# A change to a kernel

A Trainium2 kernel in Tile. Each change is traced through the code before it is run; then its result is given, and at the end why.

## The inputs

The reference program's inputs, by name, type and shape:

~~~text
x: float32 [8, 256, 1024]
ctx_4096: float32 [8, 256, 1024]
L0_attn_w_qkv: float32 [1024, 1536]
L0_attn_w_o: float32 [1024, 1024]
L0_xattn_Wq: float32 [1024, 1024]
L0_xattn_bq: float32 [1024]
L0_xattn_Wk: float32 [1024, 1024]
L0_xattn_bk: float32 [1024]
L0_ffn_qweight: int32 [8, 1024, 32]
L0_ffn_lut4: float32 [1024, 16]
L0_ffn_lut8: float32 [1024, 256]
L0_ffn_bias: float32 [1024]
~~~

## The kernel

This version passes the check below. Parts that the changes do not touch are left out, as marked.

~~~python
from contextlib import ExitStack
import concourse.bass as bass
import concourse.tile as tile
from concourse import mybir
from concourse.bass import ts
from concourse.masks import make_identity
from concourse._compat import with_exitstack
F32 = mybir.dt.float32
BF16 = mybir.dt.bfloat16
I32 = mybir.dt.int32
AF = mybir.ActivationFunctionType
ALU = mybir.AluOpType
AX = mybir.AxisListType
PSUM = bass.MemoryType.PSUM
P = 128
B, S, D = 8, 256, 1024
NT = B * S // P
KC = D // P
NST = S // P
HD = 32
NKV = 8
EPS = 1e-5
EST_T = 64.0
NEG = -3.0e38
ROPE_THETA = 10000.0
def run(steps):
    for _ in steps:
        pass
@with_exitstack
def decoder_layer(
# ... lines 31 to 36 left out
    w_q: bass.AP,
    w_kv: bass.AP,
    w_o: bass.AP,
    wq: bass.AP,
    wk: bass.AP,
    wk_t: bass.AP,
    bq: bass.AP,
    bk: bass.AP,
    qweight: bass.AP,
    lut4: bass.AP,
    lut8: bass.AP,
    f_bias: bass.AP,
    rope: bass.AP,
    bit: bass.AP,
    out: bass.AP,
):
    nc = tc.nc
    const = ctx.enter_context(tc.tile_pool(name="const", bufs=1))
    small = ctx.enter_context(tc.tile_pool(name="small", bufs=4))
    dram = ctx.enter_context(tc.tile_pool(name="dram", bufs=1, space=bass.MemoryType.DRAM))
    p_tp = ctx.enter_context(tc.tile_pool(name="p_tp", bufs=2, space=PSUM))
    def bank(pool, tag, bufs=None):
        return pool.tile([P, 512], F32, tag=tag, name=tag, bufs=bufs)
    ident = const.tile([P, P], F32, name="ident")
    make_identity(nc, ident)
    eps = const.tile([P, 1], F32, name="eps")
    nc.vector.memset(eps, EPS)
    ones = const.tile([P, 1], F32, name="ones")
    nc.vector.memset(ones, 1.0)
    causal = const.tile([P, S], F32, name="causal")
    nc.gpsimd.memset(causal, 0.0)
    nc.gpsimd.affine_select(
        out=causal,
        in_=causal,
        compare_op=ALU.is_ge,
        fill=NEG,
        base=P,
        pattern=[[-1, S]],
        channel_multiplier=1,
    )
# ... lines 77 to 83 stand in the diff
    k_d = [dram.tile([P, 2, S], F32, name=f"k_d{b}") for b in range(B)]
    v_d = [dram.tile([P, NST, NKV * HD], F32, name=f"v_d{b}") for b in range(B)]
    h1_d = [dram.tile([P, D], F32, name=f"h1_d{t}") for t in range(NT)]
    h2_d = [dram.tile([P, D], F32, name=f"h2_d{t}") for t in range(NT)]
    def left_side(eng, a11, a12, a21, a22, s1, s2, s3, s4):
        eng.tensor_tensor(s1, a21, a22, ALU.add)
        eng.tensor_tensor(s2, s1, a11, ALU.subtract)
        eng.tensor_tensor(s3, a11, a21, ALU.subtract)
        eng.tensor_tensor(s4, a12, s2, ALU.subtract)
        return [None, a11, a12, s4, a22, s1, s2, s3]
    def right_side(eng, b11, b12, b21, b22, t1, t2, t3, t4):
        eng.tensor_tensor(t1, b12, b11, ALU.subtract)
        eng.tensor_tensor(t2, b22, t1, ALU.subtract)
# ... lines 97 to 110 stand in the diff
        yield
        zb = bank(pool, "z")
        product(5, zb, True)
        put(1, 1, zb)
        yield
        product(7, xb, False)
        add(1, 1, xb)
        yield
        product(3, zb, False)
        add(0, 1, zb)
        yield
        product(4, xb, False)
        put(1, 0, xb)
        yield
    def token_rows(a, w, n=512):
        def product(i, ps, start):
            for k in range(4):
                nc.tensor.matmul(
                    ps[:, :n],
                    lhsT=a[i][:, k, :],
                    rhs=w[i][:, k, :],
                    start=start and k == 0,
                    stop=k == 3,
                    skip_group_check=not start,
                )
        return product
    def weight_rows(w, t):
        def product(i, ps, start):
            for d in range(4):
                for k in range(4):
                    nc.tensor.matmul(
                        ps[:, ts(d, P)],
                        lhsT=w[i][:, k, ts(d, P)],
                        rhs=t[i][:, k, :],
                        start=start and d == 0 and k == 0,
                        stop=k == 3,
                        skip_group_check=True,
                    )
        return product
    def quads(pool, src, tag, width=512):
        t = [pool.tile([P, 4, width], F32, name=f"{tag}{i}", tag=f"{tag}{i}") for i in range(7)]
# ... lines 152 to 160 stand in the diff
        sums = (s[:, 0], s[:, 1], t[:, 1, low], s[:, 2])
        if side is left_side:
            return side(nc.gpsimd, t[:, 0, low], t[:, 0, high], t[:, 1, low], t[:, 1, high], *sums)
        return side(nc.gpsimd, t[:, 0, low], t[:, 1, low], t[:, 0, high], t[:, 1, high], *sums)
    def transpose_rows(dst, srcs):
        for i, half in ((i, half) for i in range(len(srcs)) for half in range(2)):
            ps = bank(p_tp, "tp")
            for q in range(4):
                nc.tensor.transpose(ps[:, ts(q, P)], srcs[i][:, ts(4 * half + q, P)], ident)
            to = dst[:, i, 4 * half : 4 * half + 4, :].rearrange("p k s -> p (k s)")
            if half:
                nc.vector.tensor_copy(to, ps)
            else:
                nc.scalar.copy(to, ps)
    def layernorm(tiles):
        n = len(tiles)
        mv = small.tile([P, n, 2], F32, tag="mv", name="mv")
        for i, t in enumerate(tiles):
            st = small.tile([P, 2, 6], F32, tag="st", name="st")
            for half in range(2):
                nc.vector.bn_stats(st[:, half, :], t[:, ts(half, 512)])
            nc.vector.bn_aggr(mv[:, i, :], st.rearrange("p a b -> p (a b)"))
        sd = small.tile([P, n], F32, tag="sd", name="sd")
        nc.scalar.activation(sd, mv[:, :, 1], AF.Sqrt, bias=eps)
        rs = small.tile([P, n], F32, tag="rs", name="rs")
        nc.vector.reciprocal(rs, sd)
        for i, t in enumerate(tiles):
# ... lines 188 to 296 stand in the diff
        n = HD * 4 * jn
        pairs = acc[:, :n].rearrange("p (r j i two) -> p r j i two", r=4, j=jn, two=2)
        order = "p (j r i two) -> p r j i two" if jn == 4 else "p (r j i two) -> p r j i two"
        ra = f_pool.tile([P, 512], F32, tag="ra", name="ra")
        rb = f_pool.tile([P, 512], F32, tag="rb", name="rb")
        pa, pb = (t[:, :n].rearrange(order, r=4, j=jn, two=2) for t in (ra, rb))
        cos, nsin, sin = (
            cs[:, st : st + 1, None, ts(i, 16)].to_broadcast([P, 4, jn, 16]) for i in range(3)
        )
        nc.vector.tensor_tensor(pa[..., 0], pairs[..., 0], cos, ALU.mult)
        nc.vector.tensor_tensor(pa[..., 1], pairs[..., 1], cos, ALU.mult)
# ... lines 308 to 320 stand in the diff
        q_t = [f_pool.tile([P, 4, S], F32, tag=f"q_t{jb}", name="q_t", bufs=1) for jb in range(2)]
        acc = {}
        def put_q(st, half, ps):
            acc[st, half] = f_pool.tile([P, 512], F32, tag="acc", name="acc", bufs=4)
            nc.scalar.copy(acc[st, half], ps)
            if (st, half) == (1, 0):
                finish_q(st, half)
        def add_q(st, half, ps):
            nc.vector.tensor_tensor(acc[st, half], ps, acc[st, half], ALU.add)
            finish_q(st, half)
        def finish_q(st, half):
            rotate(acc[st, half], st, 4, q_t[half][:, :, ts(st, P)])
        def put_kv(st, half, ps):
            n = NKV * HD
            if half:
                nc.scalar.copy(v[:, st, :], ps[:, :n])
                return
            acc[st] = f_pool.tile([P, 512], F32, tag="acc", name="acc", bufs=4)
            nc.scalar.copy(acc[st][:, :n], ps[:, :n])
            if st == 1:
                rotate(acc[st], st, 2, k_t[:, :, ts(st, P)])
        def add_kv(st, half, ps):
            n = NKV * HD
            to = v[:, st, :] if half else acc[st][:, :n]
            nc.vector.tensor_tensor(to, ps[:, :n], to, ALU.add)
# ... lines 346 to 469 stand in the diff
            to = tiles[st][:, ts(half, 512)]
            nc.vector.tensor_tensor(to, ps, to, ALU.add)
        yield from winograd(p2, token_rows(a, w2), add, add)
        layernorm(tiles)
# ... lines 474 to 510 stand in the diff
            bias = wkq[:, 4 * dh : 4 * dh + 4, None].to_broadcast([P, 4, P])
            nc.vector.tensor_tensor(to, ps.rearrange("p (d s) -> p d s", d=4), bias, ALU.add)
# ... lines 513 to 519 stand in the diff
        scale = 1.0 / D**0.5
        q2 = q2s.pop(b)
        softs[b] = []
        for st in range(NST):
            ps = bank(p3, "sc", 1)
            for d in range(KC):
                nc.tensor.matmul(
                    ps[:, :S],
                    lhsT=q2[:, d, ts(st, P)],
                    rhs=ct_b[:, d, :],
                    start=(d == 0),
                    stop=(d == KC - 1),
                )
            uh = c_pool.tile([P, D], BF16, tag="junk", name="uh")
            own = small.tile([P, 1], F32, tag="own", name="own")
            nc.vector.tensor_tensor_reduce(
                uh, h[b][st], u_bc, 1.0, bqk, op0=ALU.mult, op1=ALU.add, accum_out=own
            )
            nm = small.tile([P, 1], F32, tag="nm2", name="nm2")
            nc.vector.tensor_reduce(nm, ps[:, :S], AX.X, ALU.max)
            nc.vector.tensor_tensor(nm, nm, own, ALU.add)
            nc.vector.tensor_tensor(nm, own, nm, ALU.subtract)
            nc.vector.tensor_scalar(nm, nm, scale, None, ALU.mult)
            pr = c_pool.tile([P, S], F32, tag="pr2", name="pr2", bufs=2)
            sm = small.tile([P, 1], F32, tag="sm2", name="sm2")
            nc.scalar.activation(pr, ps[:, :S], AF.Exp, bias=nm, scale=scale, accum_out=sm)
            rsum = small.tile([P, 1], F32, tag="rs2", name="rs2")
            nc.vector.reciprocal(rsum, sm)
            softs[b].append((pr, rsum))
    def values(b):
        c_b = c_pool.tile([P, NST, D], F32, tag="c_b", name="c_b")
        nc.sync.dma_start(c_b, c[b].rearrange("(c p) d -> p c d", p=P))
        tiles = h[b]
        for st, (pr, rsum) in enumerate(softs.pop(b)):
            tp = bank(p_tp, "tp")
            for q in range(NST):
                nc.tensor.transpose(tp[:, ts(q, P)], pr[:, ts(q, P)], ident)
# ... lines 557 to 563 stand in the diff
                        lhsT=pt[:, ts(q, P)],
                        rhs=c_b[:, q, ts(half, 512)],
                        start=(q == 0),
                        stop=(q == NST - 1),
                    )
                to = tiles[st][:, ts(half, 512)]
                nc.vector.scalar_tensor_tensor(to, ps, rsum, to, op0=ALU.mult, op1=ALU.add)
        layernorm(tiles)
        for st in range(NST):
            nc.sync.dma_start(h2_d[NST * b + st], tiles[st])
    def feed_forward(b):
        tiles = h.pop(b)
        h_t = c_pool.tile([P, NST, KC, P], F32, tag="h_t2", name="h_t2")
        transpose_rows(h_t, tiles)
        a = token_sides(left_side, c_pool, "sf", h_t)
        for st, t in enumerate(tiles):
            sq = c_pool.tile([P, D], BF16, tag="junk", name="sq")
            i = NST * b + st
            nc.scalar.activation(sq, t, AF.Square, accum_out=norms[:, i : i + 1])
            nc.gpsimd.tensor_tensor(t, t, bias_bc, ALU.add)
# ... lines 584 to 594 stand in the diff
        for n, _ in enumerate(q_project(i) if i < B else range(4)):
# ... lines 596 to 602 stand in the diff
            run(feed_forward(i - 1))
    s3_stack.close()
    late = ctx.enter_context(tc.tile_pool(name="late", bufs=1))
    p4 = ctx.enter_context(tc.tile_pool(name="p4", bufs=2, space=PSUM))
    high = late.tile([P, NT], I32, name="high")
    nc.vector.tensor_scalar(high, norms, EST_T * EST_T, None, ALU.is_gt)
    most = late.tile([P, 1], F32, name="most")
    nc.vector.tensor_reduce(most, high, AX.X, ALU.max)
    ps = bank(p4, "mm")
    nc.tensor.matmul(ps[:1, :1], lhsT=most, rhs=ones, start=True, stop=True)
    count = late.tile([1, 1], I32, name="count")
    nc.vector.tensor_copy(count, ps[:1, :1])
    found = nc.values_load(count[:1, :1], min_val=0, max_val=P)
    with tc.If(found > 0):
        with tc.tile_pool(name="d", bufs=1, side="right") as d_pool:
            bits_h = d_pool.tile([P, 32], I32, name="bits_h")
            nc.sync.dma_start(bits_h, bit)
# ... lines 620 to 632 stand in the diff
                h_t = d_pool.tile([P, 1, KC, P], F32, tag="h_t", name="h_t")
                transpose_rows(h_t, [hh])
                nc.vector.tensor_tensor(hh, hh, bias_h, ALU.add)
                for half in range(2):
                    ps = bank(p4, "mm")
                    for k in range(KC):
                        nc.tensor.matmul(
                            ps,
                            lhsT=h_t[:, 0, k, :],
                            rhs=wh[k][:, ts(half, 512)],
                            start=(k == 0),
                            stop=(k == KC - 1),
                        )
                    to = hh[:, ts(half, 512)]
                    nc.vector.tensor_tensor(to, ps, to, ALU.add)
                layernorm([hh])
                y = d_pool.tile([P, D], F32, tag="y", name="y")
                nc.sync.dma_start(y, out[ts(t, P), :])
                nc.vector.copy_predicated(y, high[:, t : t + 1].to_broadcast([P, D]), hh)
                nc.sync.dma_start(out[ts(t, P), :], y)
def _rope_table(np):
    inv_freq = (1.0 / ROPE_THETA ** (np.arange(0, HD, 2, dtype=np.float32) / np.float32(HD))).astype(
        np.float32
    )
    angles = np.arange(S, dtype=np.float32)[:, None] * inv_freq[None, :]
    cos, sin = np.cos(angles), np.sin(angles)
    return np.concatenate([cos, -sin, sin], axis=1).astype(np.float32)
def kernel(**inputs):
    import numpy as np
    import concourse.bacc as bacc
    from concourse.bass_utils import run_bass_kernel_spmd
    given = {k: np.asarray(v) for k, v in inputs.items()}
    x, c = given["x"], given["ctx_4096"]
    bit = np.left_shift(np.uint32(1), np.arange(32, dtype=np.uint32)).view(np.int32)
    w_qkv = given["L0_attn_w_qkv"]
    w_o = given["L0_attn_w_o"].reshape(2, 4, 4, HD, D).transpose(0, 2, 1, 3, 4).reshape(D, D)
    wk = given["L0_xattn_Wk"]
    wk_bk = np.concatenate([wk, given["L0_xattn_bk"][:, None], np.zeros((D, 1), np.float32)], axis=1)
    def blocks(w):
        return w.reshape(2, 4, P, 2, -1).transpose(0, 3, 2, 1, 4)
    def pieces(w, n, width):
        return w.reshape(KC, P, n, width).transpose(2, 1, 0, 3)
    arrays = {
# ... lines 676 to 692 left out
        "bit": np.tile(bit, (P, 1)),
# ... lines 694 to 705 left out
~~~

## The check

Each version is built for the chip and then run in the instruction-level simulator with its race detector on. The run must end, and the outputs must be finite and agree with the reference within bounds. A version can fail by a data race, a semaphore race, a deadlock, NaN or inf, wrong values, a read of memory that it has not written, or a refusal by the build. The simulator fills memory that was never written with NaN and refuses most reads of bytes that still belong to an earlier tile. Tile gives a tile its slot at its first write; tiles of one tag take their slots in the order in which the code first writes them, while other ready work may be reordered; a deadlock over slots is found when the kernel is built.

## Change 1, to the kernel above

~~~diff
--- before.py
+++ after.py
@@ -77,7 +77,8 @@
     bqk = const.tile([P, 1], F32, name="bqk")
     wkq = const.tile([P, KC], F32, name="wkq")
     norms = const.tile([P, NT], F32, name="norms")
-    m_d = dram.tile([2, 2, P, 4, 512], F32, name="m_d")
+    m_d = dram.tile([KC, P, D + 2], F32, name="m_d")
+    wr_d = dram.tile([KC, P, D], F32, name="wr_d")
     wf_d = dram.tile([2, 2, P, 4, 512], F32, name="wf_d")
     u_d = dram.tile([D], F32, name="u_d")
     q_d = [dram.tile([2, P, 4, S], F32, name=f"q_d{b}") for b in range(B)]
@@ -97,14 +98,14 @@
         eng.tensor_tensor(t3, b22, b12, ALU.subtract)
         eng.tensor_tensor(t4, b21, t2, ALU.subtract)
         return [None, b11, b21, b22, t4, t1, t2, t3]
-    def winograd(pool, product, put, add):
-        xb = bank(pool, "x")
+    def winograd(pool, product, put, add, xbufs=None):
+        xb = bank(pool, "x", xbufs)
         product(1, xb, True)
         put(0, 0, xb)
         yield
-        yb = bank(pool, "y")
-        product(2, yb, True)
-        add(0, 0, yb)
+        zb = bank(pool, "z")
+        product(2, zb, True)
+        add(0, 0, zb)
         yield
         product(6, xb, False)
         put(0, 1, xb)
@@ -152,9 +153,9 @@
         for i in (0, 2, 1, 3):
             nc.sync.dma_start(t[i], src[i // 2, i % 2])
         return t
-    def right_quads(pool, src, tag, width=512):
+    def right_quads(eng, pool, src, tag, width=512):
         b11, b12, b21, b22, t1, t2, t4 = quads(pool, src, tag, width)
-        return right_side(nc.gpsimd, b11, b12, b21, b22, t1, t2, b12, t4)
+        return right_side(eng, b11, b12, b21, b22, t1, t2, b12, t4)
     def token_sides(side, pool, tag, t):
         s = pool.tile([P, 3, 4, P], F32, tag=tag, name=tag, bufs=1)
         low, high = slice(0, 4), slice(4, 8)
@@ -188,109 +189,119 @@
             nc.vector.tensor_scalar(
                 t, t, mv[:, i, 0:1], rs[:, i : i + 1], op0=ALU.subtract, op1=ALU.mult
             )
-    def dequant(pool, bits, planes, lut, width, put):
+    def dequant(pool, bits, planes, lut, width, bufs):
         leaves = 1 << (planes - 1)
         words = width // 32
         for oi in range(KC):
-            qw = pool.tile([P, planes, D // 32], I32, tag="qw", name="qw")
+            qw = pool.tile([P, planes, D // 32], I32, tag="qw", name="qw", bufs=bufs)
             nc.sync.dma_start(qw, qweight[:planes, ts(oi, P), :].rearrange("b o w -> o b w"))
-            lt = pool.tile([P, leaves, 2], F32, tag="lt", name="lt")
+            lt = pool.tile([P, leaves, 2], F32, tag="lt", name="lt", bufs=bufs)
             nc.sync.dma_start(lt, lut[ts(oi, P), :].rearrange("o (k two) -> o k two", two=2))
-            for i0 in range(0, D, 512):
-                row = pool.tile([P, 512], F32, tag="row", name="row")
-                for i in range(i0, i0 + 512, width):
-                    m = pool.tile([P, planes, words, 32], I32, tag="m", name="m", bufs=1)
-                    nc.vector.tensor_tensor(
-                        m,
-                        qw[:, :, i // 32 : i // 32 + words, None].to_broadcast([P, planes, words, 32]),
-                        bits[:, None, None, :].to_broadcast([P, planes, words, 32]),
-                        ALU.bitwise_and,
+            for i in range(0, D, width):
+                m = pool.tile([P, planes, words, 32], I32, tag="m", name="m")
+                nc.vector.tensor_tensor(
+                    m,
+                    qw[:, :, i // 32 : i // 32 + words, None].to_broadcast([P, planes, words, 32]),
+                    bits[:, None, None, :].to_broadcast([P, planes, words, 32]),
+                    ALU.bitwise_and,
+                )
+                m3 = m.rearrange("p b w s -> p b (w s)")
+                t = pool.tile([P, leaves, width], F32, tag="t", name="t", bufs=bufs)
+                nc.scalar.copy(t, lt[:, :, 0:1].to_broadcast([P, leaves, width]))
+                nc.vector.copy_predicated(
+                    t,
+                    m3[:, 0:1, :].to_broadcast([P, leaves, width]),
+                    lt[:, :, 1:2].to_broadcast([P, leaves, width]),
+                )
+                for lev in range(1, planes):
+                    step = 1 << lev
+                    n = leaves // step
+                    nc.vector.copy_predicated(
+                        t[:, 0::step, :],
+                        m3[:, lev : lev + 1, :].to_broadcast([P, n, width]),
+                        t[:, step // 2 :: step, :],
                     )
-                    m3 = m.rearrange("p b w s -> p b (w s)")
-                    t = pool.tile([P, leaves, width], F32, tag="t", name="t", bufs=1)
-                    nc.any.tensor_copy(t, lt[:, :, 0:1].to_broadcast([P, leaves, width]))
-                    nc.vector.copy_predicated(
-                        t,
-                        m3[:, 0:1, :].to_broadcast([P, leaves, width]),
-                        lt[:, :, 1:2].to_broadcast([P, leaves, width]),
-                    )
-                    for lev in range(1, planes):
-                        step = 1 << lev
-                        n = leaves // step
-                        nc.vector.copy_predicated(
-                            t[:, 0::step, :],
-                            m3[:, lev : lev + 1, :].to_broadcast([P, n, width]),
-                            t[:, step // 2 :: step, :],
-                        )
-                    nc.any.tensor_copy(row[:, i - i0 : i - i0 + width], t[:, 0, :])
-                    yield
-                put(oi, row, i0)
+                nc.sync.dma_start(wr_d[oi, :, i : i + width], t[:, 0, :])
                 yield
-    s1_stack = ExitStack()
-    dq = s1_stack.enter_context(tc.tile_pool(name="dq", bufs=1))
-    bits = dq.tile([P, 32], I32, name="bits")
-    def keep_low(oi, row, i0):
-        tp = bank(p_tp, "tp")
-        for q in range(4):
-            nc.tensor.transpose(tp[:, ts(q, P)], row[:, ts(q, P)], ident)
-        stage = dq.tile([P, 4, P], F32, tag="stage", name="stage")
-        nc.scalar.copy(stage.rearrange("p q o -> p (q o)"), tp)
-        nc.gpsimd.dma_start(wf_d[i0 // 512, oi // 4, :, :, ts(oi % 4, P)], stage)
-    low = dequant(dq, bits, 4, lut4, 64, keep_low)
-    def low_steps(n):
-        for _ in range(n):
-            next(low, None)
-    p1 = s1_stack.enter_context(tc.tile_pool(name="p1", bufs=1, space=PSUM))
+    def transpose_weights(pool, oi, put):
+        row = pool.tile([P, D], F32, tag="row", name="row")
+        nc.sync.dma_start(row, wr_d[oi])
+        for half in range(2):
+            tp = bank(p_tp, "tp")
+            for q in range(4):
+                nc.tensor.transpose(tp[:, ts(q, P)], row[:, ts(4 * half + q, P)], ident)
+            put(tp, half)
+    m_stack = ExitStack()
+    m_pool = m_stack.enter_context(tc.tile_pool(name="m", bufs=1))
     third = (D + 2) // 3
-    with tc.tile_pool(name="m", bufs=2, side="right") as m_pool:
-        wq_0 = m_pool.tile([P, KC, P], F32, tag="wq", name="wq")
-        nc.sync.dma_start(wq_0, wq[0])
-        wks = []
+    def weight_product():
+        bq_bc = m_pool.tile([P, D], F32, name="bq_bc")
+        nc.sync.dma_start(bq_bc, bq.partition_broadcast(P))
+        wide = m_pool.tile([P, D], F32, tag="wide", name="wide")
+        nc.sync.dma_start(wide, bk.partition_broadcast(P))
+        nc.vector.tensor_tensor_reduce(
+            wide, wide, bq_bc, 1.0, 0.0, op0=ALU.mult, op1=ALU.add, accum_out=bqk
+        )
         for n in range(3):
-            t = m_pool.tile([P, KC, third], F32, tag=f"wk{n}", name="wk", bufs=1)
-            nc.sync.dma_start(t, wk[n])
-            wks.append(t)
-        nc.sync.dma_start(bits, bit)
-        bq_bc = m_pool.tile([P, D], F32, name="bq_bc", bufs=1)
-        nc.sync.dma_start(bq_bc, bq.partition_broadcast(P))
-        bk_bc = m_pool.tile([P, D], F32, tag="wide", name="bk_bc")
-        nc.sync.dma_start(bk_bc, bk.partition_broadcast(P))
-        nc.vector.tensor_tensor_reduce(
-            bk_bc, bk_bc, bq_bc, 1.0, 0.0, op0=ALU.mult, op1=ALU.add, accum_out=bqk
-        )
-        w_pool = s1_stack.enter_context(tc.tile_pool(name="wa", bufs=1))
-        for i in range(KC):
-            wq_i = wq_0
-            if i:
-                wq_i = m_pool.tile([P, KC, P], F32, tag="wq", name="wq")
+            wk_n = m_pool.tile([P, KC, third], F32, tag="wk", name="wk", bufs=2)
+            nc.sync.dma_start(wk_n, wk[n])
+            for i in range(KC):
+                wq_i = m_pool.tile([P, KC, P], F32, tag="wq", name="wq", bufs=2)
                 nc.sync.dma_start(wq_i, wq[i])
-            m = m_pool.tile([P, D + 2], F32, tag="m", name="m")
-            for n in range(3):
-                ps = bank(p1, "mm", 2)[:, :third]
+                yield
+                ps = bank(p2, "z")[:, :third]
                 for k in range(KC):
                     nc.tensor.matmul(
                         ps,
                         lhsT=wq_i[:, k, :],
-                        rhs=wks[n][:, k, :],
+                        rhs=wk_n[:, k, :],
                         start=(k == 0),
                         stop=(k == KC - 1),
                     )
-                nc.scalar.copy(m[:, ts(n, third)], ps)
-                low_steps(2)
-            nc.sync.dma_start(
-                m_d[i // 4, :, :, i % 4, :].rearrange("n p c -> p n c"),
-                m[:, :D].rearrange("p (n c) -> p n c", n=2),
-            )
-            nc.sync.dma_start(u_d[ts(i, P)].rearrange("(p o) -> p o", o=1), m[:, D : D + 1])
-            wide = m_pool.tile([P, D], F32, tag="wide", name="wide")
-            nc.sync.dma_start(wide, wk_t[ts(i, P), :])
-            nc.vector.tensor_tensor_reduce(
-                wide, wide, bq_bc, 1.0, 0.0, op0=ALU.mult, op1=ALU.add, accum_out=wkq[:, i : i + 1]
-            )
-            if i == 0:
-                w1q = right_quads(w_pool, w_q, "wq")
-                w1kv = right_quads(w_pool, w_kv, "wkv", NKV * HD)
+                m = m_pool.tile([P, third], F32, tag="m", name="m", bufs=2)
+                nc.scalar.copy(m, ps)
+                nc.sync.dma_start(m_d[i, :, ts(n, third)], m)
+                if n == 2:
+                    u = D - 2 * third
+                    nc.sync.dma_start(u_d[ts(i, P)].rearrange("(p o) -> p o", o=1), m[:, u : u + 1])
+                    wide = m_pool.tile([P, D], F32, tag="wide", name="wide")
+                    nc.sync.dma_start(wide, wk_t[ts(i, P), :])
+                    nc.vector.tensor_tensor_reduce(
+                        wide, wide, bq_bc, 1.0, 0.0, op0=ALU.mult, op1=ALU.add,
+                        accum_out=wkq[:, i : i + 1],
+                    )
+    dq = m_stack.enter_context(tc.tile_pool(name="dq", bufs=1))
+    bits = dq.tile([P, 32], I32, name="bits")
+    low = dequant(dq, bits, 4, lut4, 128, 2)
+    def low_steps(n):
+        for _ in range(n):
+            next(low, None)
+    def low_transposes(oi):
+        def put(tp, half):
+            stage = dq.tile([P, 4, P], F32, tag="stage", name="stage")
+            nc.scalar.copy(stage.rearrange("p q o -> p (q o)"), tp)
+            nc.sync.dma_start(wf_d[half, oi // 4, :, :, ts(oi % 4, P)], stage)
+        transpose_weights(dq, oi, put)
+    s1_stack = ExitStack()
+    p1 = s1_stack.enter_context(tc.tile_pool(name="p1", bufs=2, space=PSUM))
+    w_pool = s1_stack.enter_context(tc.tile_pool(name="wa", bufs=1, side="right"))
     f_pool = s1_stack.enter_context(tc.tile_pool(name="f", bufs=2, side="right"))
+    def tokens_of(b):
+        xt = f_pool.tile([P, NST, KC, P], F32, tag="xt", name="xt")
+        for st, half in ((0, 0), (0, 1), (1, 1), (1, 0)):
+            low_high = slice(4 * half, 4 * half + 4)
+            nc.sync.dma_start(xt[:, st, low_high], x_t[b, :, st, low_high])
+            if b == 0 and st == 0:
+                nc.sync.dma_start(raw_q[2 * half], w_q[half, 0])
+        return xt
+    raw_q = [w_pool.tile([P, 4, 512], F32, name=f"wq{i}") for i in range(7)]
+    xt_0 = tokens_of(0)
+    nc.sync.dma_start(raw_q[1], w_q[0, 1])
+    nc.sync.dma_start(raw_q[3], w_q[1, 1])
+    b11, b12, b21, b22, t1, t2, t4 = raw_q
+    w1q = right_side(nc.vector, b11, b12, b21, b22, t1, t2, b12, t4)
+    w1kv = right_quads(nc.vector, w_pool, w_kv, "wkv", NKV * HD)
+    nc.sync.dma_start(bits, bit)
     cs = f_pool.tile([P, NST, 48], F32, name="cs", bufs=1)
     nc.sync.dma_start(cs, rope.rearrange("(s p) a -> p s a", p=P))
     def rotate(acc, st, jn, to):
@@ -308,13 +319,16 @@
         nc.vector.tensor_tensor(pb[..., 0], pairs[..., 1], nsin, ALU.mult)
         nc.vector.tensor_tensor(pb[..., 1], pairs[..., 0], sin, ALU.mult)
         nc.gpsimd.tensor_tensor(ra[:, :n], ra[:, :n], rb[:, :n], ALU.add)
-        tp = bank(p_tp, "tp")
-        for j in range(jn):
-            nc.tensor.transpose(tp[:, ts(j, P)], ra[:, ts(j, P)], ident)
-        nc.scalar.copy(to, tp[:, :n].rearrange("p (j s) -> p j s", j=jn))
+        def turn():
+            tp = bank(p_tp, "tp")
+            for j in range(jn):
+                nc.tensor.transpose(tp[:, ts(j, P)], ra[:, ts(j, P)], ident)
+            tp = tp[:, :n].rearrange("p (j s) -> p j s", j=jn)
+            nc.scalar.mul(to, tp, 1.0 / HD**0.5 if jn == 4 else 1.0)
+        later.append(turn)
+    later = []
     def front(b):
-        xt = f_pool.tile([P, NST, KC, P], F32, tag="xt", name="xt")
-        nc.sync.dma_start(xt, x_t[b])
+        xt = tokens_of(b) if b else xt_0
         a = token_sides(left_side, f_pool, "sx", xt)
         k_t = f_pool.tile([P, 2, S], F32, tag="k_t", name="k_t", bufs=1)
         v = f_pool.tile([P, NST, NKV * HD], F32, tag="v", name="v", bufs=1)
@@ -346,124 +360,129 @@
             if not half:
                 rotate(acc[st], st, 2, k_t[:, :, ts(st, P)])
         yield from winograd(p1, token_rows(a, w1q), put_q, add_q)
-        for jb in range(2):
-            nc.sync.dma_start(q_d[b][jb], q_t[jb])
+        def keep_q():
+            for jb in range(2):
+                nc.sync.dma_start(q_d[b][jb], q_t[jb])
+        later.append(keep_q)
         yield from winograd(p1, token_rows(a, w1kv, NKV * HD), put_kv, add_kv)
-        nc.sync.dma_start(k_d[b], k_t)
-        nc.sync.dma_start(v_d[b], v)
+        def keep_kv():
+            nc.sync.dma_start(k_d[b], k_t)
+            nc.sync.dma_start(v_d[b], v)
+        later.append(keep_kv)
+    n = 0
+    due = []
     for b in range(B):
         for _ in front(b):
-            low_steps(1)
-    run(low)
+            for f in due:
+                f()
+            due, later[:] = later[:], []
+            n += 1
+            if n % 3 == 0:
+                low_steps(1)
+    for f in due + later:
+        f()
     s1_stack.close()
-    w_pool = ctx.enter_context(tc.tile_pool(name="w", bufs=1))
-    m_pool = ctx.enter_context(tc.tile_pool(name="mq", bufs=1))
+    w_pool = ctx.enter_context(tc.tile_pool(name="w", bufs=1, side="right"))
+    o_stack = ExitStack()
+    p2 = o_stack.enter_context(tc.tile_pool(name="p2", bufs=1, space=PSUM))
+    o_pool = o_stack.enter_context(tc.tile_pool(name="o", bufs=2, side="right"))
     a_stack = ExitStack()
-    p2 = a_stack.enter_context(tc.tile_pool(name="p2", bufs=1, space=PSUM))
     a_pool = a_stack.enter_context(tc.tile_pool(name="a", bufs=2, side="right"))
-    h_pool = a_stack.enter_context(tc.tile_pool(name="ha", bufs=4, side="right"))
-    k_diags = []
-    for i in range(2):
-        kd = a_pool.tile([P, 2, 4, S], F32, tag=f"kd{i}", name="kd", bufs=1)
-        nc.gpsimd.memset(kd, 0.0)
-        k_diags.append(kd)
+    fetched = {}
     def fetch_qkv(b):
-        q_t = [a_pool.tile([P, 4, S], F32, tag="q_t", name="q_t", bufs=3) for _ in range(2)]
+        k_t = a_pool.tile([P, 2, S], F32, tag="k_t", name="k_t")
+        nc.sync.dma_start(k_t, k_d[b])
+        q_t = []
+        for jb in range(2):
+            t = a_pool.tile([P, 4, S], F32, tag="q_t", name="q_t", bufs=3)
+            nc.sync.dma_start(t, q_d[b][jb])
+            q_t.append(t)
         v = a_pool.tile([P, NST, NKV * HD], F32, tag="v", name="v")
-        k_diag = k_diags[b % 2]
-        nc.sync.dma_start(q_t[0], q_d[b][0])
-        for r in range(4):
-            rows = slice(HD * r, HD * r + HD)
-            nc.sync.dma_start(k_diag[rows, :, r, :], k_d[b][rows])
         nc.sync.dma_start(v, v_d[b])
-        nc.sync.dma_start(q_t[1], q_d[b][1])
-        return q_t, k_diag, v
-    fetched = {0: fetch_qkv(0)}
-    w2 = right_quads(w_pool, w_o, "w")
-    def softmax_block(q_t, k_diag, jb, j, st, r0, nr, pt):
-        scale = 1.0 / HD**0.5
-        nk = P * (st + 1)
-        ps = bank(p2, "sc", 2)
-        nc.tensor.matmul(
-            ps,
-            lhsT=q_t[jb][:, j, ts(st, P)],
-            rhs=k_diag[:, jb, r0 : r0 + nr, :nk],
-            start=True,
-            stop=True,
-        )
-        pr = a_pool.tile([P, 512], F32, tag="pr", name="pr", bufs=4)
-        pr3 = pr.rearrange("p (h t) -> p h t", h=nr)
-        nc.vector.tensor_tensor(
-            pr3,
-            ps.rearrange("p (h t) -> p h t", h=nr),
-            causal[:, None, S - nk :].to_broadcast([P, nr, nk]),
-            ALU.add,
-        )
-        nm = small.tile([P, nr], F32, tag="nm", name="nm")
-        nc.vector.tensor_reduce(nm, pr3, AX.X, ALU.max)
-        nc.vector.tensor_scalar(nm, nm, -scale, None, ALU.mult)
-        sums = small.tile([P, nr], F32, tag="sums", name="sums")
-        for i in range(nr):
-            nc.scalar.activation(
-                pr3[:, i, :],
-                pr3[:, i, :],
-                AF.Exp,
-                bias=nm[:, i : i + 1],
-                scale=scale,
-                accum_out=sums[:, i : i + 1],
-            )
-        rsum = small.tile([P, nr], F32, tag="rsum", name="rsum")
-        nc.vector.reciprocal(rsum, sums)
-        nc.gpsimd.tensor_tensor(
-            pr3, pr3, rsum[:, :, None].to_broadcast([P, nr, nk]), ALU.mult
-        )
-        tp = bank(p_tp, "tp")
-        for q in range(4):
-            nc.tensor.transpose(tp[:, ts(q, P)], pr[:, ts(q, P)], ident)
-        to = pt[:, : st + 1, r0 : r0 + nr, :]
-        src = tp.rearrange("p (r k s) -> p k r s", r=nr, k=st + 1)
-        if st:
-            nc.scalar.copy(to, src)
-        else:
-            nc.vector.tensor_copy(to, src)
+        fetched[b] = q_t, k_t, v
+    fetch_qkv(0)
+    w2 = right_quads(nc.gpsimd, w_pool, w_o, "w")
     o_ts = {}
-    def attend(b, between):
-        q_t, k_diag, v = fetched.pop(b)
-        if b + 1 < B:
-            fetched[b + 1] = fetch_qkv(b + 1)
-        o_t = a_pool.tile([P, NST, KC, P], F32, tag="o_t", name="o_t")
-        o_ts[b] = o_t
-        for jb in range(2):
-            for st in range(NST):
-                pv = bank(p2, "pv", 1)
-                for j0 in range(0, 4, 2):
-                    pts = []
-                    for j in range(j0, j0 + 2):
-                        pt = a_pool.tile([P, NST, 4, P], F32, tag="pt", name="pt", bufs=4)
-                        for r0, nr in ((0, 2), (2, 2)) if st else ((0, 4),):
-                            softmax_block(q_t, k_diag, jb, j, st, r0, nr, pt)
-                        pts.append(pt)
-                    for j, pt in zip(range(j0, j0 + 2), pts):
-                        for kt in range(st + 1):
-                            for r in range(4):
-                                nc.tensor.matmul(
-                                    pv[HD * r : HD * r + HD, ts(j, P)],
-                                    lhsT=v[:, kt, ts(4 * jb + r, HD)],
-                                    rhs=pt[:, kt, r, :],
-                                    start=(kt == 0),
-                                    stop=(kt == st),
-                                    tile_position=(0, HD * r),
-                                )
-                    next(between, None)
-                nc.scalar.copy(
-                    o_t[:, st, 4 * jb : 4 * jb + 4, :].rearrange("p k s -> p (k s)"), pv
+    class Visit:
+        def __init__(self, b, jb, st, j0, nj):
+            self.b, self.jb, self.st, self.j0, self.nj = b, jb, st, j0, nj
+            self.nk = P * (st + 1)
+        def scores(self):
+            q_t, k_t, self.v = fetched[self.b]
+            self.ps = [p2.tile([P, 2, 512], F32, tag=f"sc{i}", name="sc") for i in range(2)]
+            for j in range(self.nj):
+                for r in range(4):
+                    rows = slice(HD * r, HD * r + HD)
+                    nc.tensor.matmul(
+                        self.ps[r // 2][:, r % 2, j * self.nk : (j + 1) * self.nk],
+                        lhsT=q_t[self.jb][rows, self.j0 + j, ts(self.st, P)],
+                        rhs=k_t[rows, self.jb, : self.nk],
+                        start=True,
+                        stop=True,
+                    )
+        def softmax(self):
+            n, nk = 2 * self.nj, self.nk
+            self.pr = []
+            for half in range(2):
+                pr = a_pool.tile([P, n, nk], F32, tag="pr", name="pr", bufs=4)
+                nc.vector.tensor_tensor(
+                    pr,
+                    self.ps[half].rearrange("p r (j t) -> p (r j) t", t=nk),
+                    causal[:, None, S - nk :].to_broadcast([P, n, nk]),
+                    ALU.add,
                 )
-        run(between)
+                nm = small.tile([P, n], F32, tag="nm", name="nm")
+                nc.vector.tensor_reduce(nm, pr, AX.X, ALU.max, negate=True)
+                sums = small.tile([P, n], F32, tag="sums", name="sums")
+                for i in range(n):
+                    nc.scalar.activation(
+                        pr[:, i, :],
+                        pr[:, i, :],
+                        AF.Exp,
+                        bias=nm[:, i : i + 1],
+                        accum_out=sums[:, i : i + 1],
+                    )
+                rsum = small.tile([P, n], F32, tag="rsum", name="rsum")
+                nc.vector.reciprocal(rsum, sums)
+                nc.gpsimd.tensor_tensor(
+                    pr, pr, rsum[:, :, None].to_broadcast([P, n, nk]), ALU.mult
+                )
+                self.pr.append(pr)
+        def turn(self, half):
+            st, nj = self.st, self.nj
+            if half == 0:
+                self.pt = a_pool.tile([P, st + 1, 4, nj, P], F32, tag="pt", name="pt")
+            blocks = self.pr[half].rearrange("p n (k s) -> p (n k) s", s=P)
+            for i in range(2):
+                tp = bank(p_tp, "tp")
+                for q in range(4):
+                    nc.tensor.transpose(tp[:, ts(q, P)], blocks[:, 4 * i + q, :], ident)
+                to = self.pt[:, :, 2 * half + i, :, :]
+                src = tp.rearrange("p (j k s) -> p k j s", j=nj, k=st + 1)
+                if st:
+                    nc.scalar.copy(to, src)
+                else:
+                    nc.vector.tensor_copy(to, src)
+        def values(self):
+            b, st, nj = self.b, self.st, self.nj
+            pv = bank(p_tp, "tp")[:, : nj * P]
+            for kt in range(st + 1):
+                for r in range(4):
+                    nc.tensor.matmul(
+                        pv[HD * r : HD * r + HD, :],
+                        lhsT=self.v[:, kt, ts(4 * self.jb + r, HD)],
+                        rhs=self.pt[:, kt, r, :, :],
+                        start=(kt == 0),
+                        stop=(kt == st),
+                        tile_position=(0, HD * r),
+                    )
+            j = 4 * self.jb + self.j0
+            nc.scalar.copy(o_ts[b][:, st, j : j + nj, :].rearrange("p k s -> p (k s)"), pv)
     def project(b):
-        a = token_sides(left_side, a_pool, "so", o_ts.pop(b))
+        a = token_sides(left_side, o_pool, "so", o_ts.pop(b))
         tiles = []
         for st in range(NST):
-            t = h_pool.tile([P, D], F32, tag="h", name="h")
+            t = o_pool.tile([P, D], F32, tag="h", name="h", bufs=4)
             nc.sync.dma_start(t, x[ts(NST * b + st, P), :])
             tiles.append(t)
         def add(st, half, ps):
@@ -474,37 +493,104 @@
         for st in range(NST):
             nc.sync.dma_start(h1_d[NST * b + st], tiles[st])
         yield
-    for b in range(B):
-        attend(b, project(b - 1) if b else iter(()))
-    run(project(B - 1))
-    a11, a12, a21, a22 = (m_pool.tile([P, 4, 512], F32, name=f"m{i}") for i in range(4))
-    for t, src in ((a11, m_d[0, 0]), (a12, m_d[1, 0]), (a21, m_d[0, 1]), (a22, m_d[1, 1])):
-        nc.sync.dma_start(t, src)
+    product = weight_product()
+    def products(n):
+        for _ in range(n):
+            next(product, None)
+            yield
+    def weights_turned(n):
+        for _ in range(n):
+            low_transposes(turned[0])
+            turned[0] += 1
+            yield
+    turned = [0]
+    mw = []
+    def cross_weights():
+        m_stack.close()
+        pool = ctx.enter_context(tc.tile_pool(name="mq", bufs=1))
+        quad = {}
+        for kh, dh in ((0, 0), (0, 1), (1, 1), (1, 0)):
+            quad[dh, kh] = t = pool.tile([P, 4, 512], F32, name=f"m{dh}{kh}")
+            nc.sync.dma_start(
+                t, m_d[4 * kh : 4 * kh + 4, :, ts(dh, 512)].rearrange("k p c -> p k c")
+            )
+        sums = [pool.tile([P, 4, 512], F32, name=f"ms{i}") for i in range(3)]
+        a21 = quad[1, 0]
+        mw.extend(
+            left_side(
+                nc.gpsimd, quad[0, 0], quad[0, 1], a21, quad[1, 1], sums[0], sums[1], a21, sums[2]
+            )
+        )
+    ROUNDS = [(jb, *r) for jb in range(2) for r in ((0, 0, 4), (1, 0, 2), (1, 2, 2))]
+    visits = [Visit(b, *r) for b in range(B) for r in ROUNDS]
+    EACH = len(ROUNDS)
+    LAG = 2
+    todo = iter(())
+    left, portions = 0, 1
+    def fill():
+        nonlocal left, portions
+        n = -(-left // portions)
+        for _ in range(n):
+            next(todo, None)
+        left, portions = left - n, portions - 1
+    def chain(*its):
+        for it in its:
+            yield from it
+    todo, left, portions = products(12), 12, 2 * (EACH + LAG)
+    for k in range(len(visits) + LAG):
+        b = k // EACH
+        if k < len(visits):
+            if k % EACH == 0:
+                o_ts[b] = o_pool.tile([P, NST, KC, P], F32, tag="o_t", name="o_t")
+            visits[k].scores()
+        if k >= LAG:
+            visits[k - LAG].values()
+        if k >= EACH and k % EACH == LAG:
+            run(todo)
+            parts, left = [project(b - 1)], 8
+            if b <= 4:
+                parts.append(products(3 if b < 4 else 4))
+                left += 3 if b < 4 else 4
+            if 3 <= b <= 5:
+                parts.append(weights_turned(3 if b < 5 else 2))
+                left += 3 if b < 5 else 2
+            todo, portions = chain(*parts), 2 * EACH
+            if b == 3:
+                assert next(low, None) is None
+            if b == 6:
+                cross_weights()
+        if k < len(visits):
+            visits[k].softmax()
+            if k % EACH == 1 and b + 1 < B:
+                fetch_qkv(b + 1)
+        fill()
+        if k % 2 == 0:
+            low_steps(3)
+        if 1 <= k <= len(visits):
+            visits[k - 1].turn(0)
+        fill()
+        if 1 <= k <= len(visits):
+            visits[k - 1].turn(1)
+    run(todo)
     a_stack.close()
     s3_stack = ExitStack()
-    p3 = s3_stack.enter_context(tc.tile_pool(name="p3", bufs=1, space=PSUM))
-    ms_pool = s3_stack.enter_context(tc.tile_pool(name="ms", bufs=1, side="right"))
-    c_pool = s3_stack.enter_context(tc.tile_pool(name="c", bufs=1, side="right"))
-    ms = [ms_pool.tile([P, 4, 512], F32, name=f"ms{i}") for i in range(3)]
-    mw = left_side(nc.vector, a11, a12, a21, a22, ms[0], ms[1], a21, ms[2])
-    u_bc = c_pool.tile([P, D], F32, name="u_bc")
+    c1_pool = s3_stack.enter_context(tc.tile_pool(name="c1", bufs=1))
+    u_bc = c1_pool.tile([P, D], F32, name="u_bc")
     nc.sync.dma_start(u_bc, u_d.partition_broadcast(P))
-    bias_bc = c_pool.tile([P, D], F32, name="bias_bc")
-    nc.sync.dma_start(bias_bc, f_bias.partition_broadcast(P))
     h = {}
     q2s = {}
     softs = {}
     def fetch_h(b):
         h[b] = []
         for st in range(NST):
-            t = c_pool.tile([P, D], F32, tag="h", name="h", bufs=6)
+            t = c1_pool.tile([P, D], F32, tag="h", name="h", bufs=6)
             nc.sync.dma_start(t, h1_d[NST * b + st])
             h[b].append(t)
     def q_project(b):
-        h_t = c_pool.tile([P, NST, KC, P], F32, tag="h_t", name="h_t")
+        h_t = c1_pool.tile([P, NST, KC, P], F32, tag="h_t", name="h_t")
         transpose_rows(h_t, h[b])
-        t = token_sides(right_side, c_pool, "th", h_t)
-        q2 = c_pool.tile([P, KC, S], F32, tag="q2", name="q2")
+        t = token_sides(right_side, c1_pool, "th", h_t)
+        q2 = c1_pool.tile([P, KC, S], F32, tag="q2", name="q2")
         q2s[b] = q2
         def put(dh, st, ps):
             to = q2[:, 4 * dh : 4 * dh + 4, ts(st, P)]
@@ -513,7 +599,7 @@
         def add(dh, st, ps):
             to = q2[:, 4 * dh : 4 * dh + 4, ts(st, P)]
             nc.vector.tensor_tensor(to, ps.rearrange("p (d s) -> p d s", d=4), to, ALU.add)
-        return winograd(p3, weight_rows(mw, t), put, add)
+        return winograd(p3, weight_rows(mw, t), put, add, 2)
     def score(b):
         ct_b = c_pool.tile([P, KC, S], F32, tag="ct_b", name="ct_b")
         nc.sync.dma_start(ct_b, c_t[b])
@@ -557,7 +643,7 @@
             pt = c_pool.tile([P, S], F32, tag="pt2", name="pt2", bufs=2)
             nc.scalar.copy(pt, tp[:, :S])
             for half in range(2):
-                ps = bank(p3, "pv", 1)
+                ps = bank(p3, "pv", 2)
                 for q in range(NST):
                     nc.tensor.matmul(
                         ps,
@@ -584,11 +670,17 @@
         def add(st, half, ps):
             to = tiles[st][:, ts(half, 512)]
             nc.vector.tensor_tensor(to, ps, to, ALU.add)
-        yield from winograd(p3, token_rows(a, wf), add, add)
+        yield from winograd(p3, token_rows(a, wf), add, add, 2)
         layernorm(tiles)
         for st in range(NST):
             nc.sync.dma_start(out[ts(NST * b + st, P), :], tiles[st])
     fetch_h(0)
+    run(project(B - 1))
+    o_stack.close()
+    p3 = s3_stack.enter_context(tc.tile_pool(name="p3", bufs=1, space=PSUM))
+    c_pool = s3_stack.enter_context(tc.tile_pool(name="c", bufs=1, side="right"))
+    bias_bc = c_pool.tile([P, D], F32, name="bias_bc")
+    nc.sync.dma_start(bias_bc, f_bias.partition_broadcast(P))
     for i in range(B + 1):
         if i + 1 < B:
             fetch_h(i + 1)
@@ -596,7 +688,7 @@
             if n == 3 and i > 0:
                 values(i - 1)
         if i == 0:
-            wf = right_quads(w_pool, wf_d, "w")
+            wf = right_quads(nc.gpsimd, w_pool, wf_d, "w")
         if i < B:
             score(i)
         if i > 0:
@@ -620,13 +712,12 @@
             bias_h = d_pool.tile([P, D], F32, name="bias_h")
             nc.sync.dma_start(bias_h, f_bias.partition_broadcast(P))
             wh = [d_pool.tile([P, D], F32, name=f"wh{k}") for k in range(KC)]
-            def keep_high(oi, row, i0):
-                tp = bank(p_tp, "tp")
+            def put(tp, half):
                 for q in range(4):
-                    nc.tensor.transpose(tp[:, ts(q, P)], row[:, ts(q, P)], ident)
-                for q in range(4):
-                    nc.scalar.copy(wh[i0 // P + q][:, ts(oi, P)], tp[:, ts(q, P)])
-            run(dequant(d_pool, bits_h, 8, lut8, 64, keep_high))
+                    nc.scalar.copy(wh[4 * half + q][:, ts(oi, P)], tp[:, ts(q, P)])
+            run(dequant(d_pool, bits_h, 8, lut8, 64, 1))
+            for oi in range(KC):
+                transpose_weights(d_pool, oi, put)
             for t in range(NT):
                 hh = d_pool.tile([P, D], F32, tag="hh", name="hh")
                 nc.sync.dma_start(hh, h2_d[t])
~~~

### Trace

1. Hunks in order.
   - `m_d` becomes [8, P, 1026]; `wr_d` [8, P, 1024] is new.
   - `winograd`: the "y" bank becomes a "z" bank; `xbufs` is new.
   - `right_quads` takes an engine.
   - `dequant` writes `wr_d`; `transpose_weights` reads it.
   - The m product becomes the generator `weight_product`, using p2 "z".
   - The first loads go through `tokens_of` and `raw_q`.
   - `rotate` defers its transposes through `later`, and scales q.
   - Attention becomes `Visit`: tags sc0, sc1, pr, pt, and "tp" for pv.
   - A main loop with `fill`, `chain` and `cross_weights` replaces `attend`.
   - Pools c1, p3 and c are split; p3 gets x 2, pv 2.
   - The high branch refills `wr_d`.

2. PSUM banks.
   - p1: x and z at bufs 2 make 4, with p_tp's 2 making 6.
   - p2: sc0 and sc1 are `[P, 2, 512]` F32, 4 KiB or 2 banks each, so 4; x and z add 2; p_tp 2. Total 8 exactly.
   - p3: x 2, z 1, sc 1, pv 2, p_tp 2. Total 8. `o_stack.close()` frees p2 before p3 opens.

3. Scores. `lhsT=q_t[self.jb][rows, ...]` takes 32 partitions from 32r, so four row tiles can run together. May two of them hit one bank? The Trainium skill says different row tiles must not write one bank at once. The output is `self.ps[r // 2][:, r % 2, ...]`: r=0 goes to sc0's first bank, 1 to its second, 2 and 3 to sc1's. Each row tile owns a bank, and the j=1 group of r returns to r's bank. Columns: st=0 has 4×128=512, st=1 has 2×256=512. `start=True` at j=1 clears bits, not j=0's finished data. No `tile_position` is given, and r=3 starts at 96; the skill page allows starts 0/32/64/96 matching the operand. How the builder derives the position is not printed.

4. Softmax and turn, by shape.
   - `"p r (j t) -> p (r j) t"`: r steps 512 = nj·nk, so it merges. pr is [P, 8, 128] or [P, 4, 256], 4096 bytes.
   - The causal slice at st=0 starts at column 128, giving p ≥ t; at st=1 it starts at 0.
   - The scale left the exponent, and `nc.scalar.mul(to, tp, 1.0 / HD**0.5 if jn == 4 else 1.0)` puts it on q only. exp(s − max) with the negated max agrees.
   - Blocks run (r j k), four per r, so `4 * i + q` with i selects r = 2·half+i. That equals `2 * half + i` in pt, with source order (j k s).
   - `values` uses v head 4·jb+r, the same head as k_t row group r of block jb, since the jn=2 order keeps (r j) flat. The o_t index is 4·jb+j0, as feed to `project`. Its four column tiles write separate quadrants of one bank, each with its own start.

5. Slots in the main loop. Trip k: scores(k), values(k−2), softmax(k), turn(k−1).
   - pr, 4 slots: k writes two while k−1 holds two; k−2's were read by turn(k−2) in trip k−1.
   - pt, 2 slots: values(k−2) precedes turn(k−1).
   - v, 2 slots: `fetch_qkv(b + 1)` runs at k=6b+1, where values(6b−1), the last reader of v[b−1], is already written.
   - q_t, 3 slots for 4 tiles: does `q_t[b+1][1]` deadlock? It needs q_t[b][0], last read by scores(6b+2), one trip later. Those scores need sc slots freed by softmax(6b+1), q_t[b] and the already loaded k_t[b], so the load waits alone and no cycle forms.
   - o_t, 2 slots: o_t[b] is first written at k=6b+2; project(b−2) was spent by fills through k=6b+1.

6. Counts.
   - `front` yields 14 times, 112 in all; every third gives 37 low steps. Even k from 0 to 18 give 30 more: 67. `dequant` yields 8×8=64 and ends on call 65, so it is used up before k=20; `assert next(low, None) is None` there holds in any case, since the bare `yield` gives None too.
   - `weight_product` yields 24 and ends on call 25; 12+3+3+3+4=25.
   - `weights_turned` 3+3+2=8=KC, starting at b=3 after the assertion.
   - `project` yields 7+1=8, matching `left = 8`. Portions: 16 for k=0..7, then 12 per six trips; the last, from k=44, ends at 49. No division by zero.
   - `cross_weights` at k=38 follows `run(todo)`, so products and transposes are finished when `m_stack` closes.

7. Deferred work. One rotate per step at most (steps 2, 5, 6, 7 for q; 2, 7 for k). A turn runs one yield later, so two ra slots suffice. Could `keep_q` precede step 7's turn? It is appended during step 8 and runs at yield 9; that turn runs at yield 8. `keep_kv` runs at the next batch's yield 2, before k_t or v is rewritten there (step 9 onward). After the last batch `due + later` is turn, then keep_kv.

8. Weight layouts. n=2 holds columns 684..1025, so column 1024 is u=340, correct. `quad[0, 1]` is dh 0, kh 1, the old `m_d[1, 0]`; a21 likewise. Overwriting a21 as s3 follows its last use, and it is not returned. `raw_q[2 * half]` from `w_q[half, 0]` matches the i//2, i%2 order of `quads`. `wr_d` is written before `wr_d[oi]` is read; the high branch's `put` sees the live loop `oi`.

9. SBUF, bytes against about 208 KiB (about 212,800).
   - const 1728, small 1536: 3264.
   - m: 4096+4096+21888+8192+2752 = 41024. dq: 128+1024+128+2048+8192+4096+2048 = 17664. Left: 61952.
   - Stage 1 right: wa 86016, f 51584; sum 199552.
   - Attention right: w 57344, o 16384+6144+16384=38912, a 4096+12288+4096+16384+16384=53248. Sum 211456, leaving about 1,400.
   - After a closes: 3264+mq 57344+c1 51200+w 57344+o 38912 = 208064.
   - With c (printed tiles, 40960) instead of o: 210112.
   - High branch about 208 300.
   All fit; closing orders per side are last-in first-out.

10. Winograd's z. Product 2's tile is read by `add(0, 0, zb)` before product 5 takes a new z, and products follow project in `chain`, so no two z tiles overlap in need. x keeps its bits from product 1, since z is another bank.

11. Weighing. No fault found. The riskiest new access is the row-tiled score matmul, closed by `self.ps[r // 2][:, r % 2, ...]`, which gives each row tile a bank. Residual risks are a builder objection to the start at partition 96 and the margin of about 1,400 bytes. The forecast is that the version passes.

Verdict before the run: it passes the check (chance of passing: 77 in 100).

### Result

The version passed the check. It also gave the right result on a Trainium2 chip.

## Why change 1 passed

A near version produced NaN or inf:

~~~text
NonfiniteError: m_d_83 has 43520 nan elements, 16.6015625%
~~~

From that version to this one:

~~~diff
--- before.py
+++ after.py
@@ -550,6 +550,6 @@
             parts, left = [project(b - 1)], 8
             if b <= 4:
-                parts.append(products(3))
-                left += 3
+                parts.append(products(3 if b < 4 else 4))
+                left += 3 if b < 4 else 4
             if 3 <= b <= 5:
                 parts.append(weights_turned(3 if b < 5 else 2))
@@ -557,5 +557,5 @@
             todo, portions = chain(*parts), 2 * EACH
             if b == 3:
-                run(low)
+                assert next(low, None) is None
             if b == 6:
                 cross_weights()
~~~

The place most easily broken is the hand-counted schedule of `weight_product()`. Its `yield` stands before each product's matmuls and its store to `m_d`, so after 24 `next` calls the generator is parked at the 24th yield and the last product has not been issued. The 25th call issues it. `products(12)` and then `products(3 if b < 4 else 4)` for b = 1 to 4 give 12+3+3+3+4 = 25. The list with the last of these calls is used up by `run(todo)` at k=32 at the latest, before `cross_weights()` at k=38 closes `m_stack` and reads `m_d`.

The near version gave 12+3·4 = 24 calls. The lost item is n=2, i=7: `m_d[7, :, 684:1026]`. The tile for kh=1, dh=1 reads `m_d[4 * kh : 4 * kh + 4, :, ts(dh, 512)]`, which is 4·128·512 = 262144 elements. Its unwritten columns 684 to 1023 are 340 on 128 partitions, so 43520 elements or 16.6015625%, exactly the message. The same lost item also holds the last `u_d` piece and `wkq` column.

The rule comes from Python's generators in the code: a body whose work follows its `yield` needs one more call than it has yields. The NaN comes from the simulator's fill. No run of the near version on a chip is shown.

The trace in hindsight. The forecast was right. Step 6 decided it: "`weight_product` yields 24 and ends on call 25; 12+3+3+3+4=25", together with the `run(todo)` that precedes `cross_weights` at k=38. Step 3 left open how the builder derives the row tile for operands that start at partition 96, and step 9 summed only the printed tiles of `c_pool`. The pass, in the simulator and on the chip, settles both the partition-96 start and the margin of about 1,400 bytes for this kernel.

To carry over. When a generator's work is spread over a schedule by hand-counted `next` calls, note whether its `yield` comes before or after the work, and count the calls up to the first reader of what it writes. With the `yield` first, the last item needs one call more than the number of yields.
